# A change to a kernel

A Trainium2 kernel in raw Bass. Each change is traced through the code before it is run; then its result is given, and at the end why.

## The inputs

From the reference program:

~~~python
kernel_name = 'mk_gnn_resnorm_d1_gnn_r8_ec00a8'
~~~

The reference program's inputs, by name, type and shape:

~~~text
x: float32 [6250, 128]
src: int32 [200000]
dst: int32 [200000]
edge_attr_128: float32 [200000, 128]
L0_gnn_Wq: float32 [8, 128, 16]
L0_gnn_Wk: float32 [8, 128, 16]
L0_gnn_Wv: float32 [8, 128, 16]
L0_gnn_Wke: float32 [8, 128, 16]
L0_gnn_Wve: float32 [8, 128, 16]
L0_gnn_gq: float32 [8, 16]
L0_gnn_bq: float32 [8, 16]
L0_gnn_gk: float32 [8, 16]
L0_gnn_bk: float32 [8, 16]
L0_gnn_gv: float32 [8, 16]
L0_gnn_bv: float32 [8, 16]
L0_gnn_gke: float32 [8, 16]
L0_gnn_bke: float32 [8, 16]
L0_gnn_gve: float32 [8, 16]
L0_gnn_bve: float32 [8, 16]
L0_gnn_relk_W: float32 [32, 16]
L0_gnn_relk_b: float32 [16]
L0_gnn_relk_g: float32 [16]
L0_gnn_relk_beta: float32 [16]
L0_gnn_relv_W: float32 [32, 16]
L0_gnn_relv_b: float32 [16]
L0_gnn_relv_g: float32 [16]
L0_gnn_relv_beta: float32 [16]
L0_gnn_z_W: float32 [16, 16]
L0_gnn_z_b: float32 [16]
L0_gnn_z_g: float32 [16]
L0_gnn_z_beta: float32 [16]
~~~

## The kernel

This version passes the check below. Parts that the changes do not touch are left out, as marked.

~~~python
import numpy as np
import concourse.bass as bass
from concourse import mybir
from contextlib import ExitStack
P = 128
N, E, F, H, D = 6250, 200000, 128, 8, 16
C = D - 1
HC = H * C
TILES = 4
GE = TILES * P
GROUPS = -(-E // GE)
KT = -(-E // (P * P))
ROWS = KT * P
KF_P = E // ROWS
FULL_T = E // P
PART_E = E - FULL_T * P
BLOCKS = -(-N // P)
NODES = BLOCKS * P
LAST = N - (BLOCKS - 1) * P
EPS = 1e-5
AW = H * (2 * C + 1)
CHUNKS = P // H
CT = -(-(-(-E // P)) // CHUNKS)
CE = CT * P
PLACES = CHUNKS * CE
BIG = 1.0e30
FAR = 8000
OUT_RANK = 256.0
ZERO_ROW = GROUPS * GE
SUM_ROWS = ZERO_ROW + P + ROWS
QROWS = N + P
BATCH = 3
BE = BATCH * GE
BATCHES = -(-GROUPS // BATCH)
FEAT_PAD = BATCHES * BE - E
NW = 3 * HC + F + 2 * HC
FB = 4
ONES = 0x3F803F80
UNROLL = 12
PEEL = 25
STORE_LAG = 12
CB = P // CHUNKS
CODE_SETS = -(-BLOCKS // CB)
FIRSTS_AT = 385
ZG = 1
def edge_attention(nc, a, out):
    f32, bf16, i32, u32 = mybir.dt.float32, mybir.dt.bfloat16, mybir.dt.int32, mybir.dt.uint32
    ctx = ExitStack()
    with ctx:
        def sb(name, shape, dt=f32):
            return ctx.enter_context(nc.sbuf_tensor(name, shape, dt))
        def dram(name, shape, dt=f32):
            return nc.dram_tensor(name, shape, dt, kind="Internal").ap()
# ... lines 54 to 64 left out
        banks = ctx.enter_context(nc.psum_tensor("banks", [P, 8, 512], f32))
        bank = [banks[:, i, :] for i in range(8)]
# ... lines 67 to 81 left out
        def sb_mid(name, shape, dt=f32):
            return mid.enter_context(nc.sbuf_tensor(name, shape, dt))
# ... lines 84 to 92 left out
        def sb_late(name, shape, dt=f32):
            return ctx.enter_context(nc.sbuf_tensor(name, shape, dt, side="right"))
        late = dict(firsts=sb_late("firsts", [P, KT, AW]), ends=sb_late("ends", [P, 3]), oc=sb_late("in_chunk", [P, BLOCKS, CHUNKS]),
                    ocx=sb_late("in_chunk_spans", [P, CODE_SETS * P]), idx=sb_late("lse_rows", [P, BLOCKS], i32), nident=sb_late("neg_ident", [P, P]),
                    same_c=sb_late("same_chunk", [P, CB, CHUNKS]), same_b=sb_late("same_head", [P, CB, H]), cen=sb_late("centring", [P, 2, H, D]),
                    s_first=nc.alloc_semaphore(name="firsts_loaded"))
# ... lines 99 to 104 left out
class Phase:
    def __init__(self, nc):
        self.nc, self.scope, self.sems = nc, ExitStack(), []
    def sb(self, name, shape, dt=mybir.dt.float32):
        return self.scope.enter_context(self.nc.sbuf_tensor(name, shape, dt))
    def sem(self, name):
        self.sems.append(self.nc.alloc_semaphore(name=name))
        return self.sems[-1]
    def close(self, clear):
        self.scope.close()
        if clear:
            self.nc.clear_and_free_semaphores(clear)
def start(nc, a, t):
    f32, bf16, i32, u32 = mybir.dt.float32, mybir.dt.bfloat16, mybir.dt.int32, mybir.dt.uint32
    ALU, ACT, AX = mybir.AluOpType, mybir.ActivationFunctionType, mybir.AxisListType
    banks, bank, ident, table = t["banks"], t["bank"], t["ident"], t["table"]
    ph = Phase(nc)
    sb, sem = ph.sb, ph.sem
    PAIRS = BLOCKS // 2
    NP = PAIRS + 1
    assert BLOCKS % 2 == 1
    SLOTS = 4
    SETS = -(-BLOCKS // SLOTS)
    PICKS = [(0, 16), (16, 34), (34, BLOCKS)]
    XR = 4
    SETS_AT = 12
    SET_AT = {c: [k for k in range(SETS) if min(9 * k // 8, SETS_AT) == c] for c in range(SETS_AT + 1)}
    LB_AT = SETS_AT
    FEAT_AT, FRESH_AT, KEY_AT = 16, 18, 20
    RANK_AT = 1
    ZEROS_AT = 15
    assert LB_AT < NP
    t.update(w_node=sb("w_node", [P, NW]), table_bias=sb("table_bias", [P, 2 * HC]), q_bias=sb("q_bias", [P, F]))
# ... lines 138 to 270 left out
    EDGES, CONSTS, MASKS = 13, 27 + C, 8
    SMALLS = 5 + 2 + 2 + 10 + 3
# ... lines 273 to 280 left out
    def picked(b0, b1):
        w = 2 * KT + 1
        return bank[3 + PICKS.index((b0, b1)) % 2][:, 0:(b1 - b0) * w].rearrange("p (b c) -> p b c", c=w)
    def pair(n):
        if not 0 <= n < NP:
            return None
        return (2 * n, 2, P) if n < PAIRS else (BLOCKS - 1, 1, LAST)
    with nc.allow_non_contiguous_dma(reason="small weight and index layouts"), nc.Block(no_gpsimd_drain=True) as block:
        @block.sync
        def _(sp):
# ... lines 291 to 294 left out
            LOW = 96
# ... lines 296 to 307 left out
            def load_x(n):
                if pair(n):
                    b, nb, rows = pair(n)
                    if n >= XR:
                        sp.wait_ge(s_xt, n - XR + 1)
                    sp.dma_start(xb[0:rows, n % XR, 0:nb, :], a["x"][P * b:P * b + nb * rows, :].rearrange("(b p) f -> p b f", p=rows)).then_inc(s_x[n % XR], 16)
# ... lines 314 to 322 left out
            for c in range(NP + 3):
# ... lines 324 to 351 left out
                if c == ZEROS_AT:
                    sp.wait_ge(s_pool2, MASKS + 4)
                    sp.dma_start(t["q_rank"][N:N + P, :], zero_q[:]).then_inc(s_st, 16)
                    sp.dma_start(t["sums_d"][ZERO_ROW:SUM_ROWS, :].rearrange("(k p) c -> p k c", p=P), zero_s[:].unsqueeze(1).to_broadcast([P, 1 + KT, AW])).then_inc(s_st, 16)
                n = c - 3
                if pair(n):
# ... lines 358 to 449 left out
        ALL_MASKS = MASKS + 4
        @block.vector
        def _(dve):
            v = nc.vector
            done = [0]
            def link(ins):
                done[0] += 1
                ins.then_inc(s_chain, 1)
                dve.wait_ge(s_chain, done[0])
# ... lines 459 to 522 left out
            def tiles_of(i):
                b0, b1 = PICKS[i]
                dve.wait_ge(s_pick, i + 1)
                link(v.tensor_tensor(out=cmp_t[:, b0:b1, :], in0=n_f[:, b0:b1].unsqueeze(2).to_broadcast([P, b1 - b0, KT]),
                                     in1=picked(b0, b1)[:, :, 0:KT], op=ALU.subtract))
                link(v.tensor_tensor(out=cmp_t[:, b0:b1, :], in0=cmp_t[:, b0:b1, :], in1=picked(b0, b1)[:, :, KT:2 * KT], op=ALU.is_gt))
                link(v.tensor_reduce(out=t_f[:, b0:b1], in_=cmp_t[:, b0:b1, :], axis=AX.X, op=ALU.add))
                link(v.tensor_tensor(out=t_f[:, b0:b1], in0=t_f[:, b0:b1], in1=picked(b0, b1)[:, :, 2 * KT], op=ALU.add))
                v.tensor_copy(out=t_i[:, b0:b1], in_=t_f[:, b0:b1]).then_inc(s_t, 1)
# ... lines 532 to 571 left out
            def count(k):
                nb = min(SLOTS, BLOCKS - SLOTS * k)
                bs = slice(SLOTS * k, SLOTS * k + nb)
                dve.wait_ge(s_hit[k], 16 * nb)
                if k >= 1:
                    dve.wait_ge(s_cnt, k)
                link(v.tensor_tensor(out=cmp4[:, 0:nb, :], in0=hits[:, bs, 0:P], in1=n_f[:, bs].unsqueeze(2).to_broadcast([P, nb, P]), op=ALU.is_lt))
                link(v.tensor_copy(out=w_of[:, bs], in_=hits[:, bs, P]))
                v.tensor_reduce(out=cnt[:, bs], in_=cmp4[:, 0:nb, :], axis=AX.X, op=ALU.add).then_inc(s_cnt, 1)
            def rank_rows():
                dve.wait_ge(s_cnt, SETS)
# ... lines 583 to 595 left out
            def sum_rows():
                link(v.tensor_tensor(out=t["degree"][:], in0=lb_next[:], in1=lb[:, 0:BLOCKS], op=ALU.subtract))
                link(v.tensor_scalar(out=t["end_pos"][:], in0=lb_next[:], scalar1=-1.0, scalar2=0.0, op0=ALU.add, op1=ALU.max))
                link(v.tensor_scalar(out=j_i[:], in0=t_i[:], scalar1=TILES - 1, scalar2=None, op0=ALU.bitwise_and))
                link(v.tensor_copy(out=wk[:, 0, :], in_=j_i[:]))
                link(v.tensor_tensor(out=wk[:, 2, :], in0=pre[:], in1=w_of[:], op=ALU.subtract))
                link(v.tensor_scalar(out=wk[:, 2, :], in0=wk[:, 2, :], scalar1=float(TILES), scalar2=-float(ZERO_ROW), op0=ALU.mult, op1=ALU.add))
                link(v.scalar_tensor_tensor(out=wk[:, 2, :], in0=t_f[:], scalar=float(P), in1=wk[:, 2, :], op0=ALU.mult, op1=ALU.add))
                link(v.scalar_tensor_tensor(out=wk[:, 2, :], in0=wk[:, 0, :], scalar=-float(P - 1), in1=wk[:, 2, :], op0=ALU.mult, op1=ALU.add))
                link(v.tensor_tensor(out=wk[:, 2, :], in0=wk[:, 2, :], in1=here[:], op=ALU.mult))
                link(v.tensor_scalar(out=wk[:, 2, :], in0=wk[:, 2, :], scalar1=float(ZERO_ROW), scalar2=None, op0=ALU.add))
                link(v.tensor_copy(out=t["sum_idx"][:], in_=wk[:, 2, :]))
            def features():
                dve.wait_ge(s_dstx, 1)
                v.tensor_tensor(out=sq_rank, in0=rank[:], in1=rank[:], op=ALU.mult).then_inc(s_sqr, 1)
            def low_features():
                dve.wait_ge(s_f1, 1)
                dve.wait_ge(s_sqr, 1)
                v.tensor_tensor(out=feat[:, 2, :, :], in0=sq_rank, in1=feat[:, 1, :, :], op=ALU.subtract).then_inc(s_f2, 1)
            def fresh_flags():
                v.tensor_scalar(out=flag_b[:, :, 1:P], in0=flag[:, :, 1:P], scalar1=-BIG, scalar2=None, op0=ALU.mult).then_inc(s_fresh, 1)
                v.tensor_scalar(out=flag_b[:, :, 0], in0=linked, scalar1=BIG, scalar2=-BIG, op0=ALU.mult, op1=ALU.add).then_inc(s_fresh, 1)
# ... lines 618 to 631 left out
            for c in range(NP + 6):
# ... lines 633 to 673 left out
                if pair(n):
# ... lines 675 to 678 left out
                    v.tensor_reduce(out=var[0:rows, 0:nb, :], in_=sq[0:rows, 0:nb, :].rearrange("p b (h c) -> p b h c", c=C),
                                    axis=AX.X, op=ALU.add).then_inc(s_var, 1)
                if c == FEAT_AT:
                    features()
# ... lines 683 to 801 left out
            def pick(i):
                b0, b1 = PICKS[i]
                for b in range(b0, b1):
                    last = nc.tensor.matmul(picked(b0, b1)[:, b - b0, :], ge[:, b * P:(b + 1) * P], diff[:], start=True, stop=True)
                last.then_inc(s_pick, 1)
# ... lines 807 to 877 left out
    ph.close([])
    return ph.sems
def edges(nc, a, t):
    f32, bf16, i32, u32 = mybir.dt.float32, mybir.dt.bfloat16, mybir.dt.int32, mybir.dt.uint32
    ALU, ACT, AX = mybir.AluOpType, mybir.ActivationFunctionType, mybir.AxisListType
    table, banks, ident = t["table"], t["banks"], t["ident"]
    ph = Phase(nc)
    sb, sem = ph.sb, ph.sem
    EA, QR, RR, PR, HR, OR, AG, ZR, WR = 4, 6, 3, 6, 6, 6, 4, 3, 4
# ... lines 887 to 894 left out
    yr = sb("e_yr", [P, 2, TILES, 2 * H])
    rows = sb("e_rows", [P, RR, TILES, 2 * HC])
    p = sb("e_p", [P, PR, TILES, H, 2, D])
    z = sb("e_z", [P, ZR, TILES, 3 * H, D])
    zs = sb("e_zs", [P, WR, TILES, 3 * H])
    zln = sb("e_zln", [P, TILES, 2 * H])
    zr = sb("e_zr", [P, WR, TILES, H])
    zw = sb("e_zw", [P, WR, TILES, H, 2])
    qk0 = sb("e_qk0", [P, TILES, H])
    hh = sb("e_h", [P, HR, TILES, H, 2 * C + 1])
    oht = sb("e_oht", [P, 2, GE], bf16)
    oh = sb("e_oh", [P, OR, TILES, P])
    agg = sb("e_agg", [P, AG, TILES, AW])
    qkt = sb("e_qkt", [P, 2, P])
    y_ps, u_ps = banks[:, 0:2, 0:4 * HC], banks[:, 2:4, 0:4 * HC]
    spare = z[:].rearrange("p r t k d -> p (r t k d)")
    ge = spare[:, 0:BLOCKS * (CHUNKS + 1)].rearrange("p (b c) -> p b c", c=CHUNKS + 1)
# ... lines 912 to 918 left out
    s_k, s_ch, s_pad = sem("chunk_numbers"), sem("edges_dve_chain"), sem("firsts_padded")
    assert CB == H and PEEL + UNROLL * ((GROUPS - 1 - PEEL) // UNROLL) <= FIRSTS_AT
    eat_ps, qx_ps, agg_ps, misc = banks[:, 4, :], banks[:, 5, :], banks[:, 6, :], banks[:, 7, :]
    s_ea = [sem(f"ea_loaded{i}") for i in range(EA)]
    s_ft = [sem(f"features_cols_loaded{i}") for i in range(FB)]
    s_q = [sem(f"q_loaded{i}") for i in range(QR)]
    s_ga = [sem(f"gathered{i}") for i in range(RR)]
    s_sst = [sem(f"sums_stored{i}") for i in range(AG)]
    s_qst = [sem(f"qk_stored{i}") for i in range(2)]
    s_tr, s_eat = sem("ea_transposed"), sem("eat_copied")
    s_y, s_ysq, s_yv, s_yl, s_yr = sem("y_projected"), sem("y_squared"), sem("y_summed"), sem("y_ln"), sem("y_rstd")
    s_u, s_p, s_pt, s_psq = sem("u_projected"), sem("p_scaled"), sem("rows_added"), sem("p_squared")
    s_ohtp, s_oht, s_ohp, s_oh = sem("oht_coded"), sem("oht_ready"), sem("oh_coded"), sem("oh_ready")
    s_qx, s_pq, s_z, s_zl, s_zr = sem("q_expanded"), sem("pq_ready"), sem("z_summed"), sem("z_ln"), sem("z_rstd")
    s_qk0, s_qk, s_w2, s_h, s_zw = sem("qk_dot"), sem("qk_ready"), sem("w2_ready"), sem("h_ready"), sem("z_weight")
    s_agg, s_ags = sem("summed_to_ranks"), sem("sums_copied")
    s_qkt, s_qktc, s_init = sem("qk_transposed"), sem("qkt_copied"), sem("edges_init")
    INIT = 1
    first_rows = t["sums_d"][0:GROUPS * GE, :].rearrange("(g r j) c -> g r j c", r=P, j=TILES)
    SET_G = P // TILES
    def every(eng, body, last):
        for c in range(PEEL):
            body(c, 0, False)
        turns = (GROUPS - 1 - PEEL) // UNROLL
        with eng.Fori(0, turns) as i:
            for u in range(UNROLL):
                body(PEEL + u, i, True)
        for c in range(PEEL + UNROLL * turns, last):
            body(c, 0, False)
    def use(x, i, ring):
        return (UNROLL // ring) * i + (x // ring + 1)
    def batch(x, i):
        return (UNROLL // BATCH) * i + x // BATCH
    def is_group(x, loop):
        return loop or 0 <= x < GROUPS
    nc.clear_and_free_semaphores(t["sems"])
    def is_batch_end(x, loop):
        return is_group(x, loop) and (x % BATCH == BATCH - 1 or (not loop and x == GROUPS - 1))
    def groups_in(x, loop):
        return BATCH if loop or x % BATCH == BATCH - 1 else x % BATCH + 1
    with nc.Block(no_gpsimd_drain=True) as block:
        @block.sync
        def _(sp):
            r_used = sp.alloc_register("sp_used")
            r_w = [sp.alloc_register(f"sp_first_rank{j}") for j in range(TILES)]
            def load_firsts(kk):
                g0, g1 = kk * SET_G, min((kk + 1) * SET_G, GROUPS)
                sp.dma_start(firsts[0:(g1 - g0) * TILES, kk, :], first_rows[g0:g1, 0, :, :]).then_inc(t["s_first"], 16)
            def body(c, i, loop):
                if is_group(c, loop):
                    n, k = UNROLL * i + c, c % EA
                    if loop or c >= EA:
                        sp.wait_ge(s_tr, n - EA + 1)
                    if loop or c < GROUPS - 1:
                        sp.dma_start(ea[:, k, :, :],
                                     a["edge_attr_128"][bass.ds(GE * n, GE), :].rearrange("(j p) f -> p j f", p=P)).then_inc(s_ea[k], 16)
                    else:
                        e0 = GE * c
                        sp.dma_start(ea[:, k, 0:(E - e0) // P, :],
                                     a["edge_attr_128"][e0:FULL_T * P, :].rearrange("(j p) f -> p j f", p=P)).then_inc(s_ea[k], 16)
                        sp.dma_start(ea[0:PART_E, k, (E - e0) // P, :], a["edge_attr_128"][FULL_T * P:E, :]).then_inc(s_ea[k], 16)
                    if c % BATCH == 0:
                        b, kb = batch(c, i), (c // BATCH) % FB
                        if loop or c >= BATCH * FB:
                            used = c - BATCH * (FB - 1)
                            if loop:
                                sp.reg_alu(r_used, n, BATCH * (FB - 1), ALU.subtract)
                                used = r_used
                            sp.wait_ge(s_ohp, used)
                            sp.wait_ge(s_pt, used)
                        sp.dma_start(feat[0:3, kb, :], t["feat_d"][:, bass.ds(BE * b, BE)]).then_inc(s_ft[kb], 16)
                        sp.dma_start(gcol[:, kb, :], t["cols"][:, bass.ds(BATCH * TILES * b, BATCH * TILES)]).then_inc(s_ft[kb], 16)
                x = c - 1
                if is_group(x, loop):
                    n, k = UNROLL * i + x, x % QR
                    sp.reg_load(r_w, t["rank_i"][0:1, bass.ds(TILES * n, TILES)])
                    first = [sp.snap(r_w[j], min_val=0, max_val=N) for j in range(TILES)]
                    if loop or x >= QR:
                        sp.wait_ge(s_qx, n - QR + 1)
                    for j in range(TILES):
                        sp.dma_start(qw[:, k, j, :], t["q_rank"][bass.ds(first[j], P), :]).then_inc(s_q[k], 16)
                x = c - STORE_LAG
                if is_group(x, loop):
                    n, k = UNROLL * i + x, x % AG
                    sp.wait_ge(s_ags, 2 * n + 2)
                    sp.dma_start(t["sums_d"][bass.ds(GE * n, GE), :].rearrange("(r j) c -> r (j c)", j=TILES),
                                 agg[:, k, :, :].rearrange("p j c -> p (j c)")).then_inc(s_sst[k], 16)
                kk = c - FIRSTS_AT
                if not loop and (0 <= kk < KT - 2 or c == (KT - 1) * SET_G + STORE_LAG + 1):
                    kk = min(kk, KT - 2)
                    if kk in (0, KT - 2):
                        for k in range(AG):
                            sp.wait_ge(s_sst[k], 16 * len(range(k, (kk + 1 if kk else KT - 2) * SET_G, AG)))
                    load_firsts(kk)
                if is_batch_end(x, loop):
                    b, kb, ng = batch(x, i), (x // BATCH) % 2, groups_in(x, loop)
                    sp.wait_ge(s_qktc, b + 1)
                    sp.dma_start(t["qk_d"][:, bass.ds(BE * b, GE * ng)].rearrange("h (t e) -> t h e", e=P), qkt[0:H * TILES * ng, kb, :]).then_inc(s_qst[kb], 16)
            every(sp, body, GROUPS + STORE_LAG)
            for k in range(AG):
                sp.wait_ge(s_sst[k], 16 * len(range(k, GROUPS, AG)))
            sp.wait_ge(s_pad, 1)
            load_firsts(KT - 1)
            for k in range(2):
                sp.wait_ge(s_qst[k], 16 * len(range(k, BATCHES, 2)))
        @block.tensor
        def _(pe):
            def sums(x, i, loop, half):
                if is_group(x, loop):
                    n = UNROLL * i + x
                    if half == 0:
                        pe.wait_ge(s_h, n + 1)
                        pe.wait_ge(s_qk, n + 1)
                        pe.wait_ge(s_oh, n + 1)
                    if half or loop or x >= 1:
                        pe.wait_ge(s_ags, 2 * n + half)
                    for j in (2 * half, 2 * half + 1):
                        last = nc.tensor.matmul(agg_ps[:, (j % 2) * AW:(j % 2 + 1) * AW], oh[:, x % OR, j, :],
                                                hh[:, x % HR, j, :, :].rearrange("p h e -> p (h e)"), start=True, stop=True)
                    last.then_inc(s_agg, 1)
            def project(x, i, at, out_ps, s_out):
                for j in range(TILES):
                    last = nc.tensor.matmul(out_ps[:, j // 2, (j % 2) * 2 * HC:(j % 2 + 1) * 2 * HC], eat[:, x % 4, j * P:(j + 1) * P],
                                            t["w_edge"][:, at:at + 2 * HC], start=True, stop=True)
                last.then_inc(s_out, 1)
            def body(c, i, loop):
                x = c - 4
                if is_group(x, loop):
                    n, kb = UNROLL * i + x, (x // BATCH) % FB
                    pe.wait_ge(s_ft[kb], 32 * (i + (x // BATCH) // FB + 1))
                    if loop or x >= 2:
                        pe.wait_ge(s_oh, n - 1)
                    elif x == 1:
                        pe.wait_ge(s_oht, 1)
                    nc.tensor.matmul(misc, t["nfeat"][:], feat[:, kb, (x % BATCH) * GE:(x % BATCH + 1) * GE], start=True, stop=True).then_inc(s_ohtp, 1)
                if is_group(c, loop):
                    n, k = UNROLL * i + c, c % EA
                    pe.wait_ge(s_ea[k], 16 * use(c, i, EA) if loop or c < GROUPS - 1 else 16 * use(c, i, EA) + 16)
                    if loop or c >= 1:
                        pe.wait_ge(s_eat, n)
# ... lines 1059 to 1065 left out
                if is_group(x, loop):
                    n = UNROLL * i + x
                    pe.wait_ge(s_eat, n + 1)
                    if loop or x >= 1:
                        pe.wait_ge(s_ysq, n)
                    project(x, i, 0, y_ps, s_y)
                x = c - 10
                if is_batch_end(x, loop):
                    n, ng = UNROLL * i + x, groups_in(x, loop)
                    x0 = x - (ng - 1)
                    pe.wait_ge(s_qk, n + 1)
                    pe.wait_ge(s_eat, UNROLL * i + c + 1 if is_group(c, loop) else GROUPS)
                    if loop or x >= BATCH:
                        pe.wait_ge(s_qktc, batch(x, i))
                    h0 = x0 % HR
                    src = hh[:, h0:h0 + ng, :, :, 2 * C].rearrange("p g t h -> p (g t h)")
                    nc.tensor.transpose(eat_ps[0:H * TILES * ng, 0:P], src, ident[:]).then_inc(s_qkt, 1)
                x = c - 5
                if is_group(x, loop):
                    n, k, kb = UNROLL * i + x, x % QR, (x // BATCH) % FB
                    pe.wait_ge(s_oht, n + 2 if loop or x < GROUPS - 1 else n + 1)
                    for j in range(TILES):
                        at = (x % BATCH) * GE + j * P
                        last = nc.tensor.matmul(misc[:, j * P:(j + 1) * P], feat[:, kb, at:at + P], t["nfeat"][:], start=True, stop=True)
                    last.then_inc(s_ohp, 1)
                    pe.wait_ge(s_q[k], 64 * use(x, i, QR))
                    if loop or x >= 1:
                        pe.wait_ge(s_pq, n)
                    for j in range(TILES):
                        for part in range(3):
                            last = nc.tensor.matmul(qx_ps[:, j * F:(j + 1) * F], oht[:, x % 2, j * P:(j + 1) * P],
                                                    qw[:, k, j, part * F:(part + 1) * F], start=(part == 0), stop=(part == 2))
                    last.then_inc(s_qx, 1)
                sums(c - 10, i, loop, 1)
                x = c - 3
                if is_group(x, loop):
                    n = UNROLL * i + x
                    if loop or x >= 1:
                        pe.wait_ge(s_p, n)
                    project(x, i, 2 * HC, u_ps, s_u)
            every(pe, body, GROUPS + 10)
        @block.scalar
        def _(act):
            def copy_sums(x, i, loop, half):
                if is_group(x, loop):
                    n, k = UNROLL * i + x, x % AG
                    act.wait_ge(s_agg, 2 * n + half + 1)
                    if half == 0 and (loop or x >= AG):
                        act.wait_ge(s_sst[k], 16 * (use(x, i, AG) - 1))
                    nc.scalar.activation(agg[:, k, 2 * half:2 * half + 2, :].rearrange("p j c -> p (j c)"), agg_ps[:, 0:2 * AW], ACT.Copy).then_inc(s_ags, 1)
            def body(c, i, loop):
                x = c - 4
                if is_group(x, loop):
                    n = UNROLL * i + x
                    act.wait_ge(s_ohtp, n + 1)
                    if loop or x >= 2:
                        act.wait_ge(s_qx, n - 1)
                    nc.scalar.activation(oht[:, x % 2, :], misc, ACT.Relu).then_inc(s_oht, 1)
                if is_group(c, loop):
                    n = UNROLL * i + c
                    act.wait_ge(s_tr, n + 1)
                    if loop or c >= 4:
                        act.wait_ge(s_u, n - 3)
                    nc.scalar.activation(eat[:, c % 4, :], eat_ps, ACT.Copy).then_inc(s_eat, 1)
                copy_sums(c - 10, i, loop, 0)
                x = c - 5
                if is_group(x, loop):
                    n, k = UNROLL * i + x, x % PR
                    act.wait_ge(s_pt, n + 1)
                    if loop or x >= ZR:
                        act.wait_ge(s_z, n - ZR + 1)
                    nc.scalar.activation(z[:, x % ZR, :, 0:2 * H, 0:C], p[:, k, :, :, :, 0:C].rearrange("p t h k c -> p t (h k) c"), ACT.Square).then_inc(s_psq, 1)
                x = c - 1
                if is_group(x, loop):
                    n = UNROLL * i + x
                    act.wait_ge(s_y, n + 1)
                    if loop or x >= 2:
                        act.wait_ge(s_yv, n - 1)
                    nc.scalar.activation(ysq[:, x % 2, :, :].rearrange("p (b t) c -> p b (t c)", b=2), y_ps, ACT.Square).then_inc(s_ysq, 1)
                x = c - 3
                if is_group(x, loop):
# ... lines 1147 to 1152 left out
                if is_group(x, loop):
                    n = UNROLL * i + x
                    act.wait_ge(s_ohp, n + 1)
                    if loop or x >= OR:
                        act.wait_ge(s_agg, 2 * (n - OR) + 2)
                    nc.scalar.activation(oh[:, x % OR, :, :].rearrange("p j n -> p (j n)"), misc, ACT.Relu).then_inc(s_oh, 1)
                x = c - 10
                if is_batch_end(x, loop):
# ... lines 1161 to 1166 left out
                if is_group(x, loop):
                    n = UNROLL * i + x
                    act.wait_ge(s_yl, n + 1)
                    if loop or x >= 2:
                        act.wait_ge(s_p, n - 1)
                    nc.scalar.activation(yr[:, x % 2, :, :], yln[:], ACT.Exp, scale=-0.5).then_inc(s_yr, 1)
                x = c - 7
                if is_group(x, loop):
                    n = UNROLL * i + x
                    act.wait_ge(s_z, n + 1)
                    if loop or x >= 1:
                        act.wait_ge(s_zw, n)
                    nc.scalar.activation(zln[:], zs[:, x % WR, :, 0:2 * H], ACT.Ln, bias=t["eps_c"][:, 0:1], scale=1.0 / D).then_inc(s_zl, 1)
                copy_sums(c - 10, i, loop, 1)
                x = c - 7
                if is_group(x, loop):
                    n = UNROLL * i + x
                    act.wait_ge(s_zl, n + 1)
                    if loop or x >= WR:
                        act.wait_ge(s_qk0, n - WR + 1)
                        act.wait_ge(s_h, n - WR + 1)
                    nc.scalar.activation(zr[:, x % WR, :, :], zln[:, :, 0:2 * H:2], ACT.Exp, scale=-0.5).then_inc(s_zr, 1)
                    nc.scalar.activation(zw[:, x % WR, :, :, 0], zln[:, :, 1:2 * H:2], ACT.Exp, scale=-0.5).then_inc(s_zw, 1)
            every(act, body, GROUPS + 10)
        @block.gpsimd
        def _(pool):
# ... lines 1193 to 1201 left out
            def gathers(x, i, loop, first):
                if is_group(x, loop):
                    n, k, kb = UNROLL * i + x, x % RR, (x // BATCH) % FB
                    if first == 0:
                        pool.wait_ge(s_ft[kb], 32 * (i + (x // BATCH) // FB + 1))
                        if loop or x >= RR:
                            pool.wait_ge(s_pt, n - RR + 1)
                    pool.reg_add(last_node, nodes_less_2, 1)
                    for j in (first, first + 1):
                        at = (x % BATCH) * TILES + j
                        g.indirect_dma_start(out=rows[:, k, j, :], out_offset=None, in_=table,
                                             in_offset=bass.IndirectOffsetOnAxis(ap=gcol[:, kb, at:at + 1].bitcast(u32), axis=0),
                                             bounds_check=last_node, oob_is_err=True).then_inc(s_ga[k], 16)
            def body(c, i, loop):
                gathers(c - 3, i, loop, 0)
                x = c - 9
                if is_group(x, loop):
                    n = UNROLL * i + x
                    pool.wait_ge(s_qk, n + 1)
                    pool.wait_ge(s_zw, n + 1)
                    if loop or x >= WR:
                        pool.wait_ge(s_h, n - WR + 1)
                    g.tensor_tensor(out=zw[:, x % WR, :, :, 1], in0=hh[:, x % HR, :, :, 2 * C], in1=zw[:, x % WR, :, :, 0], op=ALU.mult).then_inc(s_w2, 1)
                x = c - 8
                if is_group(x, loop):
                    n = UNROLL * i + x
                    pool.wait_ge(s_zr, n + 1)
                    if loop or x >= 1:
                        pool.wait_ge(s_qk, n)
                    g.tensor_tensor(out=qk0[:], in0=zs[:, x % WR, :, 2 * H:3 * H], in1=zr[:, x % WR, :, 0:H], op=ALU.mult).then_inc(s_qk0, 1)
                gathers(c - 3, i, loop, 2)
            every(pool, body, GROUPS + 9)
        @block.vector
        def _(dve):
# ... lines 1236 to 1239 left out
            def link(ins):
                done[0] += 1
                ins.then_inc(s_ch, 1)
                dve.wait_ge(s_ch, done[0])
# ... lines 1244 to 1249 left out
            link(v.tensor_tensor(out=oc[:], in0=ge[:, :, 0:CHUNKS], in1=ge[:, :, 1:CHUNKS + 1], op=ALU.subtract))
            link(v.tensor_reduce(out=nc_, in_=ge[:, :, 1:CHUNKS + 1], axis=AX.X, op=ALU.add))
            link(v.scalar_tensor_tensor(out=nc_, in0=nc_, scalar=-float(CE), in1=t["end_pos"][:], op0=ALU.mult, op1=ALU.add))
            link(v.tensor_copy(out=t["idx"][:], in_=nc_))
            link(v.tensor_tensor(out=ge[:, :, 0:CHUNKS], in0=t["first_pos"][:, 0:BLOCKS].unsqueeze(2).to_broadcast([P, BLOCKS, CHUNKS]),
                                 in1=thr[:, 0:CHUNKS].unsqueeze(1).to_broadcast([P, BLOCKS, CHUNKS]), op=ALU.is_lt))
            link(v.tensor_tensor(out=ocx[:, 0:BLOCKS, 1:CHUNKS], in0=oc[:, :, 1:CHUNKS], in1=ge[:, :, 1:CHUNKS], op=ALU.mult))
            link(v.tensor_reduce(out=nc_, in_=ocx[:, 0:BLOCKS, 1:CHUNKS], axis=AX.X, op=ALU.add))
            link(v.tensor_scalar(out=ocx[:, 0:BLOCKS, 0], in0=nc_, scalar1=-1.0, scalar2=1.0, op0=ALU.mult, op1=ALU.add))
            link(v.tensor_scalar(out=t["nident"][:], in0=ident[:], scalar1=-1.0, scalar2=None, op0=ALU.mult))
            link(v.tensor_scalar(out=p_i[:, 1:2], in0=p_i[:, 0:1], scalar1=CHUNKS - 1, scalar2=None, op0=ALU.bitwise_and))
            link(v.tensor_scalar(out=p_i[:, 2:3], in0=p_i[:, 0:1], scalar1=4, scalar2=None, op0=ALU.arith_shift_right))
            link(v.tensor_copy(out=p_f, in_=p_i[:, 1:3]))
            link(v.tensor_copy(out=same_c[:], in_=c_i))
            link(v.tensor_copy(out=same_b[:], in_=b_i))
            link(v.tensor_scalar(out=same_c[:], in0=same_c[:], scalar1=p_f[:, 0:1], scalar2=None, op0=ALU.is_equal))
            link(v.tensor_scalar(out=same_b[:], in0=same_b[:], scalar1=p_f[:, 1:2], scalar2=None, op0=ALU.is_equal))
            link(v.scalar_tensor_tensor(out=cen[:, 0, :, :], in0=same_b[:, :, 0:1].to_broadcast([P, H, D]), scalar=-1.0 / D,
                                        in1=ident[:].rearrange("p (h d) -> p h d", d=D), op0=ALU.mult, op1=ALU.add))
            link(v.tensor_tensor(out=cen[:, 1, :, :], in0=cen[:, 0, :, :], in1=t["rows16"][:, ZG, :].unsqueeze(1).to_broadcast([P, H, D]), op=ALU.mult))
            def body(c, i, loop):
                x = c - 9
                if is_group(x, loop):
                    n = UNROLL * i + x
                    dve.wait_ge(s_qk0, n + 1)
                    if loop or x >= HR:
                        dve.wait_ge(s_agg, 2 * (n - HR) + 2)
                        dve.wait_ge(s_qkt, batch(x - HR, i) + 1)
                    v.tensor_tensor(out=hh[:, x % HR, :, :, 2 * C], in0=qk0[:], in1=z[:, x % ZR, :, 2 * H:3 * H, C], op=ALU.add).then_inc(s_qk, 1)
                x = c - 5
                if is_group(x, loop):
                    n, k = UNROLL * i + x, x % PR
                    dve.wait_ge(s_ga[x % RR], 64 * use(x, i, RR))
                    dve.wait_ge(s_p, n + 1)
                    v.tensor_tensor(out=p[:, k, :, :, :, 0:C].rearrange("p t h k c -> p (t h k) c"), in0=p[:, k, :, :, :, 0:C].rearrange("p t h k c -> p (t h k) c"),
                                    in1=rows[:, x % RR, :, :].rearrange("p t (h c) -> p (t h) c", c=C), op=ALU.add).then_inc(s_pt, 1)
                x = c - 6
                if is_group(x, loop):
                    n, k = UNROLL * i + x, x % PR
                    dve.wait_ge(s_pt, n + 1)
                    dve.wait_ge(s_qx, n + 1)
                    if loop or x >= ZR:
                        dve.wait_ge(s_z, n - ZR + 1)
                        dve.wait_ge(s_qk, n - ZR + 1)
                    v.tensor_tensor(out=z[:, x % ZR, :, 2 * H:3 * H, :], in0=p[:, k, :, :, 0, :],
                                    in1=qx_ps.rearrange("p (t h d) -> p t h d", t=TILES, d=D), op=ALU.mult).then_inc(s_pq, 1)
                x = c - 4
                if is_group(x, loop):
                    n, k = UNROLL * i + x, x % PR
                    dve.wait_ge(s_yr, n + 1)
                    dve.wait_ge(s_u, n + 1)
                    if loop or x >= PR:
                        dve.wait_ge(s_h, n - PR + 1)
                        dve.wait_ge(s_psq, n - PR + 1)
                    v.tensor_tensor(out=p[:, k, :, :, :, 0:C].rearrange("p (b t) h k c -> p b (t h k) c", b=2),
                                    in0=u_ps.rearrange("p b (h c) -> p b h c", c=C),
                                    in1=yr[:, x % 2, :, :].rearrange("p (b t) h -> p b (t h)", b=2).unsqueeze(3).to_broadcast([P, 2, 4 * H, C]),
                                    op=ALU.mult).then_inc(s_p, 1)
                x = c - 6
                if is_group(x, loop):
                    n = UNROLL * i + x
                    dve.wait_ge(s_psq, n + 1)
                    dve.wait_ge(s_pq, n + 1)
                    if loop or x >= WR:
                        dve.wait_ge(s_zl, n - WR + 1)
                        dve.wait_ge(s_qk0, n - WR + 1)
                    v.tensor_reduce(out=zs[:, x % WR, :, :], in_=z[:, x % ZR, :, :, 0:C], axis=AX.X, op=ALU.add).then_inc(s_z, 1)
                x = c - 9
                if is_group(x, loop):
                    n, k = UNROLL * i + x, x % PR
                    dve.wait_ge(s_w2, n + 1)
                    v.tensor_tensor(out=hh[:, x % HR, :, :, 0:2 * C].rearrange("p t h (s c) -> p (t h) s c", s=2),
                                    in0=p[:, k, :, :, 1, 0:C].rearrange("p t h c -> p (t h) c").unsqueeze(2).to_broadcast([P, TILES * H, 2, C]),
                                    in1=zw[:, x % WR, :, :, :].rearrange("p t h s -> p (t h) s").unsqueeze(3).to_broadcast([P, TILES * H, 2, C]),
                                    op=ALU.mult).then_inc(s_h, 1)
                x = c - 2
                if is_group(x, loop):
                    n = UNROLL * i + x
                    dve.wait_ge(s_ysq, n + 1)
                    if loop or x >= 2:
                        dve.wait_ge(s_yl, n - 1)
                    v.tensor_reduce(out=yvar[:, x % 2, :, :], in_=ysq[:, x % 2, :, :].rearrange("p t (h c) -> p t h c", c=C), axis=AX.X, op=ALU.add).then_inc(s_yv, 1)
            every(dve, body, GROUPS + 9)
    ph.close([])
    return ph.sems
def tail(nc, a, t, out):
    f32, bf16, i32, u32 = mybir.dt.float32, mybir.dt.bfloat16, mybir.dt.int32, mybir.dt.uint32
    ALU, ACT, AX = mybir.AluOpType, mybir.ActivationFunctionType, mybir.AxisListType
    ident, rows16, banks, bank = t["ident"], t["rows16"], t["banks"], t["bank"]
    NSUB = 14
    SUB = CE // NSUB
    TIL = SUB // P
    HALF_E = SUB // 2
    RS, LR = 4, 2
    PARTS = [(0, 1), (1, 2), (2, 4), (4, 8), (8, NSUB)]
    UNITS, HALF = 2 * KT, KT * P
    SETS = -(-UNITS // 4)
    NBK, XBR, KEPT, UP = 4, 9, 36, 40
    TURNS = -(-BLOCKS // NBK)
    GROUPS_C = CODE_SETS
    assert HALF_E * 2 == SUB and TIL <= 8 and KEPT % NBK == 0 and UP % NBK == 0 and BLOCKS - KEPT <= KT
    ph = Phase(nc)
    sb, sem = ph.sb, ph.sem
# ... lines 1353 to 1357 left out
    lse_sb = sb("t_lse_sb", [P, LR, TIL, P])
    sums = sb("t_sums", [P, KEPT, AW])
    flat = sums[:].rearrange("p b c -> p (b c)")
    xt_t, st_t = flat[:, 0:2 * HALF], flat[:, 2 * HALF:4 * HALF]
# ... lines 1362 to 1370 left out
    def sums_of(n):
        b = NBK * n
        return sums[:, b:b + NBK, :] if b < KEPT else firsts[:, b - KEPT:min(b - KEPT + NBK, KT), :]
    late = lambda i, n: fresh_room[0:1, P * i:P * (i + n)]
    row, ab = late(0, 3).rearrange("o (r c) -> o r c", r=3), late(3, 2).rearrange("o (r c) -> o r c", r=2)
# ... lines 1376 to 1378 left out
    def room(*shape):
        n = int(np.prod(shape))
        got = x[:, at[0]:at[0] + n]
        at[0] += n
        return got
    blocks4 = lambda ap: ap.rearrange("p (b f) -> p b f", b=NBK)
    ring = lambda n: [blocks4(room(NBK * P)) for _ in range(n)]
# ... lines 1386 to 1415 left out
    def turn(n):
        if not 0 <= n < TURNS:
            return None
        whole = n < TURNS - 1 or BLOCKS % NBK == 0 and LAST == P
        return (NBK, P) if whole else (BLOCKS - NBK * n, LAST)
    def centred(n, rows, nb, part):
        pair = banks[rows, 3:5, :] if n % 2 == 0 else banks[rows, 5:7, :]
        both = pair.rearrange("p k (b s f) -> p k b s f", b=2, s=2)[:, :, :, part, :]
        return both if nb == NBK else both[:, 0, 0:nb, :]
    def centred_block(n, b):
        k = (3 + b // 2) if n % 2 == 0 else (5 + b // 2)
        return bank[k][:, (b % 2) * 2 * F:(b % 2 + 1) * 2 * F]
    assert TURNS * NBK - BLOCKS == 3
    with nc.allow_non_contiguous_dma(reason="rows of 512 bytes"), nc.Block(no_gpsimd_drain=True) as block:
        @block.gpsimd
        def _(pool):
# ... lines 1432 to 1436 left out
            for k in range(KT):
                pool.wait_ge(s_cbc, k // 2 + 1)
                g.indirect_dma_start(out=t["sums_d"], out_offset=bass.IndirectOffsetOnAxis(ap=t["carry_idx"][:, k:k + 1].bitcast(u32), axis=0),
                                     in_=back[:, k, :], in_offset=None,
                                     bounds_check=last_sum, oob_is_err=True, compute_op=ALU.add).then_inc(s_add, 16)
            pool.wait_ge(s_add, 16 * KT)
            def gather_sums(b):
                n = b // NBK
                g.indirect_dma_start(out=sums_of(n)[:, b - NBK * n, :], out_offset=None, in_=t["sums_d"],
                                     in_offset=bass.IndirectOffsetOnAxis(ap=t["sum_idx"][:, b:b + 1].bitcast(u32), axis=0),
                                     bounds_check=last_sum, oob_is_err=True).then_inc(s_sg, 16)
            for b in range(UP):
# ... lines 1449 to 1454 left out
            for n in range(TURNS):
# ... lines 1456 to 1458 left out
                for b in range(nb):
                    g.indirect_dma_start(out=lg[n % 3][:, b, :], out_offset=None, in_=t["lse_d"],
                                         in_offset=bass.IndirectOffsetOnAxis(ap=idx[:, NBK * n + b:NBK * n + b + 1].bitcast(u32), axis=0),
                                         bounds_check=last_row, oob_is_err=True).then_inc(s_lg[n % 3], 16)
                if 2 <= n < 2 + BLOCKS - UP:
# ... lines 1464 to 1475 left out
            def load(n):
                if turn(n):
                    nb, rows = turn(n)
                    sp.dma_start(xb[n % XBR][0:rows, 0:nb, :],
                                 a["x"][P * NBK * n:P * NBK * n + nb * rows, :].rearrange("(b p) f -> p b f", p=rows)).then_inc(s_xl[n % XBR], 16)
# ... lines 1481 to 1496 left out
        def _(dve):
            v = nc.vector
            done = [0]
            def link(ins):
                done[0] += 1
                ins.then_inc(s_ch, 1)
                dve.wait_ge(s_ch, done[0])
# ... lines 1504 to 1506 left out
            def run_sum(k):
                lo, hi = k * SUB, (k + 1) * SUB
                dve.wait_ge(s_xe, k + 1)
                dve.wait_ge(s_xd, k + 1)
                if k >= 1:
                    dve.wait_ge(s_s, k)
                v.tensor_tensor_scan(out=x[:, lo:hi], data0=ratio[:, k % RS, :], data1=x[:, lo:hi],
                                     initial=x[:, lo - 1:lo] if k else 0.0, op0=ALU.mult, op1=ALU.add).then_inc(s_s, 1)
            for k in range(NSUB):
                lo, hi = k * SUB, (k + 1) * SUB
# ... lines 1517 to 1521 left out
                v.tensor_tensor_scan(out=m[:, lo + 1:hi + 1], data0=fresh[:, lo:hi], data1=x[:, lo:hi],
                                     initial=m[:, lo:lo + 1] if k else -BIG, op0=ALU.add, op1=ALU.max).then_inc(s_m, 1)
                dve.wait_ge(s_m, k + 1)
                if k >= RS:
# ... lines 1526 to 1575 left out
            for c in range(TURNS + 6):
# ... lines 1577 to 1598 left out
                if turn(n):
# ... lines 1600 to 1602 left out
                    if n >= 2:
                        dve.wait_ge(s["l0"], n - 1)
                    v.tensor_reduce(out=la[n % 2][rr, 0:nb, :], in_=hc(lt[rr, 0:nb, :]), axis=AX.X, op=ALU.add).then_inc(s["la"], 1)
                n = c - 1
                if turn(n):
# ... lines 1608 to 1625 left out
                if turn(n):
# ... lines 1627 to 1629 left out
                    if n >= 1:
                        dve.wait_ge(s["lnv"], n)
                    v.tensor_reduce(out=var[rr, 0:nb, :], in_=hd(zq[rr, 0:nb, :]), axis=AX.X, op=ALU.add).then_inc(s["var"], 1)
                n = c - 1
                if turn(n):
                    nb, rows = turn(n)
                    rr, bs = slice(0, rows), slice(NBK * n, NBK * n + nb)
                    dve.wait_ge(s["lse"], n + 1)
                    dve.wait_ge(s_sg, 16 * (UP if n < UP // NBK else BLOCKS))
                    if n >= 1:
                        dve.wait_ge(s["ag"], n)
# ... lines 1641 to 1645 left out
                if turn(n):
# ... lines 1647 to 1653 left out
                    v.tensor_tensor(out=out_.rearrange("p (k b) (h d) -> p k (b h) d", k=2, d=D) if whole else hd(out_)[:, 0, :, :],
                                    in0=centred(n, rr, nb, 1).rearrange("p k b (h d) -> p k b h d", d=D) if whole else centred(n, rr, nb, 1).rearrange("p b (h d) -> p (b h) d", d=D),
                                    in1=(r_.rearrange("p (k b) h -> p k (b h)", k=2).unsqueeze(3).to_broadcast([rows, 2, 2 * H, D]) if whole
                                         else r_[:, 0, :].unsqueeze(2).to_broadcast([rows, H, D])), op=ALU.mult).then_inc(s["zn"], 1)
                n = c - 1
                if turn(n):
# ... lines 1660 to 1676 left out
                if turn(n):
# ... lines 1678 to 1680 left out
                    if n >= 1:
                        dve.wait_ge(s["l1"], n)
                    v.tensor_reduce(out=v1[rr, 0:nb], in_=yq[rr, 0:nb, :], axis=AX.X, op=ALU.add).then_inc(s["v1"], 1)
                n = c - 4
                if turn(n):
                    nb, rows = turn(n)
                    rr = slice(0, rows)
                    dve.wait_ge(s["y"], n + 1)
                    v.tensor_reduce(out=m1[rr, 0:nb], in_=y[rr, 0:nb, :], axis=AX.X, op=ALU.add).then_inc(s["m1"], 1)
                n = c - 4
                if turn(n):
# ... lines 1692 to 1700 left out
        def _(act):
            flags = t["fresh_d"].rearrange("(c e) -> c e", e=CE)
            def load_fresh(k):
                a0, a1_ = PARTS[k]
                act.dma_start(fresh[:, a0 * SUB:a1_ * SUB], flags[:, a0 * SUB:a1_ * SUB].unsqueeze(0).to_broadcast([H, CHUNKS, (a1_ - a0) * SUB])).then_inc(s_x[k], 16)
# ... lines 1706 to 1721 left out
            def ln_of(k):
                act.wait_ge(s_s, k + 1)
                sc_.activation(ratio[:, k % RS, :], x[:, k * SUB:(k + 1) * SUB], ACT.Ln).then_inc(s_ln, 1)
            def copy_lse(k):
                act.wait_ge(s_t, k + 1)
                if k == 0:
                    act.wait_ge(s_low, 16)
                if k >= LR:
                    act.wait_ge(s_ls[k % LR], 16 * (k // LR))
                sc_.activation(lse_sb[:, k % LR, 0:4, :].rearrange("p t c -> p (t c)"), bank[4][:, 0:4 * P], ACT.Copy).then_inc(s_lc, 1)
                sc_.activation(lse_sb[:, k % LR, 4:TIL, :].rearrange("p t c -> p (t c)"), bank[5][:, 0:(TIL - 4) * P], ACT.Copy).then_inc(s_lc, 1)
            for k in range(NSUB):
                lo, hi = k * SUB, (k + 1) * SUB
                if k == 1:
                    load_fresh(4)
                    for kk in range(SETS):
                        n = min(4, UNITS - 4 * kk) // 2
                        act.wait_ge(s_cb, kk + 1)
                        sc_.activation(back[:, 2 * kk:2 * kk + n, :], bank[6 + kk % 2][:, 0:n * 2 * P].rearrange("p (k c) -> p k c", c=2 * P)[:, :, 0:AW], ACT.Copy).then_inc(s_cbc, 1)
                act.wait_ge(s_e, k + 1)
                sc_.activation(x[:, lo:hi].rearrange("p (b e) -> p b e", b=2), banks[:, 2 * (k % 2):2 * (k % 2) + 2, 0:HALF_E], ACT.Exp).then_inc(s_xe, 1)
                act.wait_ge(s_d, k + 1)
                sc_.activation(ratio[:, k % RS, :], ratio[:, k % RS, :], ACT.Exp).then_inc(s_xd, 1)
# ... lines 1745 to 1862 left out
            def lse_rows(k):
                pe.wait_ge(s_ln, k + 1)
                if k >= 1:
                    pe.wait_ge(s_lc, 2 * k)
                else:
                    pe.wait_ge(s_occ, 2)
                for j in range(TIL):
                    at_ = bank[4][:, j * P:(j + 1) * P] if j < 4 else bank[5][:, (j - 4) * P:(j - 3) * P]
                    nc.tensor.matmul(at_, ratio[:, k % RS, j * P:(j + 1) * P], ident[:], start=True, stop=False)
                    last = nc.tensor.matmul(at_, m[:, 1 + k * SUB + j * P:1 + k * SUB + (j + 1) * P], ident[:], start=False, stop=True)
                last.then_inc(s_t, 1)
# ... lines 1874 to 1958 left out
_WEIGHTS = ["Wq", "Wk", "Wv", "Wke", "Wve", "gq", "bq", "gk", "bk", "gv", "bv", "gke", "bke", "gve", "bve",
            "relk_W", "relk_b", "relk_g", "relk_beta", "relv_W", "relv_b", "relv_g", "relv_beta", "z_W", "z_b", "z_g", "z_beta"]
def kernel(**inputs):
# ... lines 1962 to 1967 left out
    for short, name in names.items():
        arr = np.ascontiguousarray(inputs[name])
        arrays["in_" + short] = arr
        aps[short] = nc.dram_tensor("in_" + short, arr.shape, mybir.dt.from_np(arr.dtype), kind="ExternalInput").ap()
    out = nc.dram_tensor("out_0", (N, F), mybir.dt.float32, kind="ExternalOutput").ap()
# ... lines 1973 to 1976 left out
~~~

## The check

Each version is built for the chip and then run in the instruction-level simulator with its race detector on. The run must end, and the outputs must be finite and agree with the reference within bounds. A version can fail by a data race, a semaphore race, a deadlock, NaN or inf, wrong values, a read of memory that it has not written, or a refusal by the build. The simulator fills memory that was never written with NaN and refuses most reads of bytes that still belong to an earlier tile.

## Change 1, to the kernel above

~~~diff
--- before.py
+++ after.py
@@ -952,6 +952,10 @@
     def is_group(x, loop):
         return loop or 0 <= x < GROUPS
     nc.clear_and_free_semaphores(t["sems"])
+    def has_own_bank(x, loop):
+        return not loop and x >= GROUPS - 9
+    def sums_bank(x, loop, half):
+        return banks[:, half, :] if has_own_bank(x, loop) else agg_ps
     def is_batch_end(x, loop):
         return is_group(x, loop) and (x % BATCH == BATCH - 1 or (not loop and x == GROUPS - 1))
     def groups_in(x, loop):
@@ -1030,10 +1034,13 @@
                         pe.wait_ge(s_h, n + 1)
                         pe.wait_ge(s_qk, n + 1)
                         pe.wait_ge(s_oh, n + 1)
-                    if half or loop or x >= 1:
+                    if has_own_bank(x, loop):
+                        pe.wait_ge(s_ysq, GROUPS)
+                        pe.wait_ge(s_ags, 2 * n + half - 1)
+                    elif half or loop or x >= 1:
                         pe.wait_ge(s_ags, 2 * n + half)
                     for j in (2 * half, 2 * half + 1):
-                        last = nc.tensor.matmul(agg_ps[:, (j % 2) * AW:(j % 2 + 1) * AW], oh[:, x % OR, j, :],
+                        last = nc.tensor.matmul(sums_bank(x, loop, half)[:, (j % 2) * AW:(j % 2 + 1) * AW], oh[:, x % OR, j, :],
                                                 hh[:, x % HR, j, :, :].rearrange("p h e -> p (h e)"), start=True, stop=True)
                     last.then_inc(s_agg, 1)
             def project(x, i, at, out_ps, s_out):
@@ -1084,6 +1091,8 @@
                 if is_group(x, loop):
                     n, k, kb = UNROLL * i + x, x % QR, (x // BATCH) % FB
                     pe.wait_ge(s_oht, n + 2 if loop or x < GROUPS - 1 else n + 1)
+                    if not loop and x == GROUPS - 1:
+                        pe.wait_ge(s_oh, n)
                     for j in range(TILES):
                         at = (x % BATCH) * GE + j * P
                         last = nc.tensor.matmul(misc[:, j * P:(j + 1) * P], feat[:, kb, at:at + P], t["nfeat"][:], start=True, stop=True)
@@ -1112,7 +1121,7 @@
                     act.wait_ge(s_agg, 2 * n + half + 1)
                     if half == 0 and (loop or x >= AG):
                         act.wait_ge(s_sst[k], 16 * (use(x, i, AG) - 1))
-                    nc.scalar.activation(agg[:, k, 2 * half:2 * half + 2, :].rearrange("p j c -> p (j c)"), agg_ps[:, 0:2 * AW], ACT.Copy).then_inc(s_ags, 1)
+                    nc.scalar.activation(agg[:, k, 2 * half:2 * half + 2, :].rearrange("p j c -> p (j c)"), sums_bank(x, loop, half)[:, 0:2 * AW], ACT.Copy).then_inc(s_ags, 1)
             def body(c, i, loop):
                 x = c - 4
                 if is_group(x, loop):
@@ -1268,6 +1277,13 @@
                                         in1=ident[:].rearrange("p (h d) -> p h d", d=D), op0=ALU.mult, op1=ALU.add))
             link(v.tensor_tensor(out=cen[:, 1, :, :], in0=cen[:, 0, :, :], in1=t["rows16"][:, ZG, :].unsqueeze(1).to_broadcast([P, H, D]), op=ALU.mult))
             def body(c, i, loop):
+                x = c - 5
+                if is_group(x, loop):
+                    n, k = UNROLL * i + x, x % PR
+                    dve.wait_ge(s_ga[x % RR], 64 * use(x, i, RR))
+                    dve.wait_ge(s_p, n + 1)
+                    v.tensor_tensor(out=p[:, k, :, :, :, 0:C].rearrange("p t h k c -> p (t h k) c"), in0=p[:, k, :, :, :, 0:C].rearrange("p t h k c -> p (t h k) c"),
+                                    in1=rows[:, x % RR, :, :].rearrange("p t (h c) -> p (t h) c", c=C), op=ALU.add).then_inc(s_pt, 1)
                 x = c - 9
                 if is_group(x, loop):
                     n = UNROLL * i + x
@@ -1276,13 +1292,6 @@
                         dve.wait_ge(s_agg, 2 * (n - HR) + 2)
                         dve.wait_ge(s_qkt, batch(x - HR, i) + 1)
                     v.tensor_tensor(out=hh[:, x % HR, :, :, 2 * C], in0=qk0[:], in1=z[:, x % ZR, :, 2 * H:3 * H, C], op=ALU.add).then_inc(s_qk, 1)
-                x = c - 5
-                if is_group(x, loop):
-                    n, k = UNROLL * i + x, x % PR
-                    dve.wait_ge(s_ga[x % RR], 64 * use(x, i, RR))
-                    dve.wait_ge(s_p, n + 1)
-                    v.tensor_tensor(out=p[:, k, :, :, :, 0:C].rearrange("p t h k c -> p (t h k) c"), in0=p[:, k, :, :, :, 0:C].rearrange("p t h k c -> p (t h k) c"),
-                                    in1=rows[:, x % RR, :, :].rearrange("p t (h c) -> p (t h) c", c=C), op=ALU.add).then_inc(s_pt, 1)
                 x = c - 6
                 if is_group(x, loop):
                     n, k = UNROLL * i + x, x % PR
@@ -1293,6 +1302,15 @@
                         dve.wait_ge(s_qk, n - ZR + 1)
                     v.tensor_tensor(out=z[:, x % ZR, :, 2 * H:3 * H, :], in0=p[:, k, :, :, 0, :],
                                     in1=qx_ps.rearrange("p (t h d) -> p t h d", t=TILES, d=D), op=ALU.mult).then_inc(s_pq, 1)
+                x = c - 6
+                if is_group(x, loop):
+                    n = UNROLL * i + x
+                    dve.wait_ge(s_psq, n + 1)
+                    dve.wait_ge(s_pq, n + 1)
+                    if loop or x >= WR:
+                        dve.wait_ge(s_zl, n - WR + 1)
+                        dve.wait_ge(s_qk0, n - WR + 1)
+                    v.tensor_reduce(out=zs[:, x % WR, :, :], in_=z[:, x % ZR, :, :, 0:C], axis=AX.X, op=ALU.add).then_inc(s_z, 1)
                 x = c - 4
                 if is_group(x, loop):
                     n, k = UNROLL * i + x, x % PR
@@ -1305,15 +1323,6 @@
                                     in0=u_ps.rearrange("p b (h c) -> p b h c", c=C),
                                     in1=yr[:, x % 2, :, :].rearrange("p (b t) h -> p b (t h)", b=2).unsqueeze(3).to_broadcast([P, 2, 4 * H, C]),
                                     op=ALU.mult).then_inc(s_p, 1)
-                x = c - 6
-                if is_group(x, loop):
-                    n = UNROLL * i + x
-                    dve.wait_ge(s_psq, n + 1)
-                    dve.wait_ge(s_pq, n + 1)
-                    if loop or x >= WR:
-                        dve.wait_ge(s_zl, n - WR + 1)
-                        dve.wait_ge(s_qk0, n - WR + 1)
-                    v.tensor_reduce(out=zs[:, x % WR, :, :], in_=z[:, x % ZR, :, :, 0:C], axis=AX.X, op=ALU.add).then_inc(s_z, 1)
                 x = c - 9
                 if is_group(x, loop):
                     n, k = UNROLL * i + x, x % PR
~~~

### Trace

1. The diff, hunk by hunk.
 - New helpers `has_own_bank` and `sums_bank`: unlooped groups x >= GROUPS - 9 sum into PSUM bank 0 (half 0) or bank 1 (half 1) instead of `agg_ps` (bank 6).
 - PE `sums`: for those groups it waits `s_ysq` >= GROUPS and `s_ags` >= 2n + half - 1, and the output bank changes.
 - PE ohp: new wait `s_oh` >= n for the last group.
 - ACT `copy_sums`: the input bank changes.
 - DVE: the `s_pt` add moves above the `s_qk` add, and the `s_z` reduce moves above the `s_p` multiply. Buffers p, rows, z, zs.

2. Numbers. GROUPS = 391. `every` peels 25, turns = 365 // 12 = 30, and the last unlooped part starts at c = 385. In `sums`, x = c - 10, so x = 382..390 falls at c = 392..400. In the peel x is at most 14, and inside the loop `not loop` is false. PE and ACT both run to c = 400 and call the same helper with the same x, so writer and reader name the same bank.

3. Shapes. AW = 8 * 31 = 248, and two matmuls fill 496 of 512 fp32 columns of one bank. `banks[:, half, :]` is [P, 512], as `agg_ps` is. Each matmul has `start=True, stop=True` on disjoint columns. The Trainium skill (PSUM) says the first flag clears bits of the bank and not data, and nothing accumulates here. The operands are legal.

4. Does anything still use banks 0 and 1? `y_ps = banks[:, 0:2, 0:4 * HC]` is written by `project(x, i, 0, y_ps, s_y)` and read by the ACT Square that increments `s_ysq`. Value 391 means group 390's Square has completed, and that Square waited `s_y` 391. u uses banks 2 and 3, and DVE does not read 0 or 1 in this phase. The banks are free after the wait.

5. Can `s_ysq` reach 391 while PE stands at c = 392? That needs y(390) issued earlier. Its lag and the half-0 call are in left-out lines; every PE body line from the y projection on is printed and has only the half-1 call, so half 0 comes before y. Suppose y lagged by 2. ACT body c would stop at ysq(c-1) for PE body c+1, where sums(c-9, 0) waited `s_ags` 2(c-9), given by `copy_sums(c - 10, i, loop, 1)` later in ACT body c. The passing kernel would then hang. So the lag is at most 1, and y(390) is issued by c = 391. ACT reaches ysq(390) in body 391; before it come copy_sums(381, 0), fed by PE c = 391, and Square of p(386), fed by pt(386) in DVE body 391. None needs PE c = 392. No cycle.

6. Is 2n + half - 1 enough? Copy (n, h) brings `s_ags` to 2n + h + 1. The previous user of bank h is (n-1, h), whose copy gives 2n + h - 1.
 - n = 383, half 0: wait 765, and copy (382, 0) gives 765.
 - n = 390, half 1: wait 780, and copy (389, 1) gives 780.
 - n = 382: the wait 763 or 764 is immaterial because step 4 freed the banks; copy (381, 1) still reads bank 6, which nobody writes again in this phase.

 PE may write bank 1 while ACT reads bank 0; different banks do not collide. Only ACT increments `s_ags`.

7. The old wait also ordered other things. Which PE writes at c >= 392 leaned on it?
 - misc, ohtp(c-4): waits `s_oh` n - 1, covering the reader of ohp(c-6), the last misc write.
 - misc, ohp(c-5) below the last group: waits `s_oht` n + 2, the reader of ohtp(c-4).
 - misc, ohp(390) at c = 395: waits only `s_oht` 391, while misc last held ohp(389), read by oh(389). Formerly sums(385, 0) waited `s_ags` 770, whose copy (384, 1) follows oh(389) on ACT. The new count is 769, copy (384, 0), which precedes it. The added `pe.wait_ge(s_oh, n)` with n = 390 means oh(0..389) completed, so the gap is shut.
 - eat_ps for the qk transposes: waits `s_eat` GROUPS and `s_qktc`.
 - qx_ps waits `s_pq` n; u_ps waits `s_p` n.

8. Can the new `s_oh` wait hang? The ACT lag of oh is left out. If it were 6, oh(c-6) would follow eat(c), which needs PE transposes after ohtp(c-4), which waits for oh(c-6): the starting kernel would hang. So oh(389) is in ACT body 394 at the latest. It needs ohp(389), from PE c = 394, and `s_agg` 2 * 383 + 2 = 768, from PE c = 393. Both come before PE c = 395.

9. Ring users in the tail: agg slots wait `s_sst` before half 0; stores wait `s_ags` 2n + 2; hh writes wait `s_agg` 2(n-6) + 2 and `s_qkt`; oh writes wait `s_agg`. These count completed matmuls or copies whatever the bank.

10. DVE, pt(c-5) first. It carries `s_ga` and `s_p` n + 1. p(c-5) was issued in body c-1. The gather of c-5 is in Pool body c-2, which before its second half needs `s_qk` through c-11 and `s_h` through older groups, all from DVE bodies up to c-2. The gather also waits pt(c-8). So qk(c-9) is not needed, and no wait cycle forms. pt touches neither z nor hh, so the swap with qk shares no bytes.

11. pq(c-6) still follows qk(c-9) and waits `s_qk` n - 2, i.e. c - 8, which is qk(c-9): the z slot (ring 3) is released. It also waits `s_z` c - 8, z(c-9), done in body c-3.

12. z(c-6) before p(c-4). It carries all four waits. `s_psq` c - 5 comes from ACT body c-1, after pt(c-6) in DVE body c-1; earlier ACT items there are oht(c-5), eat(c-1) with u(c-5), and copy_sums(c-11, 0). Those need p(c-6) and h(c-11), both issued by DVE body c-2. `s_zl` and `s_qk0` at n - 3 cover group c-10, from ACT body c-3 and Pool body c-2. p(c-4) is needed by none. Sample c = 30: z(24) needs psq(24), ACT body 29; p(26) comes later and is consumed by pt(26) in body 31.

13. Did anybody infer p from `s_z`? PE's u projection and ACT's yr ring wait `s_p` itself; ACT's z Square and zln wait `s_z` for z and zs only. p(c-4) reuses p slot c-10, and keeps `s_h` and `s_psq` n - 5. Its bytes differ from z(c-6)'s z and zs. First trips: pt(0) at c = 5 and z(0) at c = 6 still follow the setup links that use `ge` in z. Last: z(390) at c = 396, h(390) at c = 399, inside GROUPS + 9.

14. Weighing. The riskiest new access is PE's write to bank 0 at c = 392, closed by `pe.wait_ge(s_ysq, GROUPS)`; second is ohp(390) over misc, closed by `s_oh` n. Arithmetic is unchanged. The forecast is a pass, with residual doubt from the left-out lines.

Verdict before the run: it passes the check (chance of passing: 93 in 100).

### Result

The version passed the check. It also gave the right result on a Trainium2 chip.

## Why change 1 passed

A near version failed with a data race:

~~~text
PsumBankConflict: PSUM bank conflict (core 0): PE WRITE(banks) and the earlier Activation READ(banks) both use PSUM bank 7, partitions 0-31, and nothing orders them: the earlier instruction is Activation instruction #4990 and engine PE is only synchronized with Activation instructions through #4988.
Prior Instruction I-8079 : ACT Activation wait:S[summed_to_ranks]>=768 out=[dt.float32@e_oh_set+2560:[[3072, 128], [1, 512]]] in=[dt.float32@banks_set+3584:[[4096, 128], [1, 512]], 0, 1, 0] func=ActivationFunctionType.Relu  update:S[oh_ready]++1
[cut]
~~~

From that version to this one:

~~~diff
--- before.py
+++ after.py
@@ -1092,4 +1092,6 @@
                     n, k, kb = UNROLL * i + x, x % QR, (x // BATCH) % FB
                     pe.wait_ge(s_oht, n + 2 if loop or x < GROUPS - 1 else n + 1)
+                    if not loop and x == GROUPS - 1:
+                        pe.wait_ge(s_oh, n)
                     for j in range(TILES):
                         at = (x % BATCH) * GE + j * P
~~~

The easiest place to break is the last one-hot product. ohp(390) overwrites `misc` (bank 7) at c = 395 and waits `s_oht` 391. ACT issues oht(390) before oh(389), the Relu that still reads ohp(389) from `misc`. The old sums wait covered this by chance: sums(385, 0) waited `s_ags` 770, reached by copy (384, 1), which ACT runs after oh(389). The new count `2 * n + half - 1` is 769, reached by copy (384, 0), before oh(389). The added `pe.wait_ge(s_oh, n)` with n = 390 requires oh(0..389).

The near version differs only by lacking that wait. Its message names bank 7 and an ACT Relu waiting `summed_to_ranks` >= 768 = 2 * (389 - 6) + 2, writing offset 2560 = 5 * 512, and 389 % 6 = 5: this is oh(389). PE was synchronized only through #4988, while the reader is #4990. Likely #4988 is copy (384, 0), with one Square between.

The deciding ordering comes from code and message. The PSUM page adds that two engines in one bank and quadrant collide on the chip. Banks 0 and 1 are free of y because `pe.wait_ge(s_ysq, GROUPS)` waits for the last Square that reads y.

The trace in hindsight. The forecast was right. Step 7 decided it: it found the order that 770 had given and 769 loses, and closed the gap with the new `s_oh` wait; the near version's message confirms that pair. Recounted: 391 groups, 30 turns, tail from c = 385; 765 and 780 in step 6; 768 in step 8; the DVE counts in steps 10 to 13. Step 5 (place of y and of the half-0 sums) and step 8 (lag of oh) rest on left-out lines, inferred from the hang that a longer lag would cause; step 7's claim that copy (384, 1) follows oh(389) leans on that lag too. The pass settles their doubts about a hang, and the moved DVE blocks.

To carry over. When a change weakens a semaphore count because one buffer moved to other PSUM banks, list every later write on that engine that the old count also ordered, and check the last group separately where its own wait is shorter, as with `s_oht` n + 1 instead of n + 2.
